# A change to a kernel

A Trainium2 kernel in raw Bass. Each change is traced through the code before it is run; then its result is given, and at the end why.

## The inputs

From the reference program:

~~~python
kernel_name = 'mk_seq_preln_d1_jaxref_r8_f4f777'
_drawn_inputs = setup_inputs
def setup_inputs(seed: int=0):
    np.random.seed(seed)
    _w = jnp.asarray
    def _L0_attn_setup():
        import jax, jax.numpy as jnp
        import numpy as np
        import math
        D = 128
        H = 16
        HEAD_D = D // H
        T = 256
        B = 4
        key = jax.random.key(seed)
        k1, k2, k3 = jax.random.split(key, 3)
        x = jax.random.normal(k1, (B, T, D), dtype=jnp.float32)
        w_attn = jax.random.normal(k2, (D, D + 2 * HEAD_D), dtype=jnp.float32) * (1.0 / math.sqrt(D))
        w_proj = jax.random.normal(k3, (D, D), dtype=jnp.float32) * (1.0 / math.sqrt(D))
        return {'x': x, 'w_attn': w_attn, 'w_proj': w_proj}
    _L0_attn_in = _L0_attn_setup()
    def _L0_ffn_setup():
        import jax, jax.numpy as jnp
        import numpy as np
        DIM = 128
        HEADS = 8
        NUM_EXPERTS = 8192
        NUM_KEYS = 32
        DIM_KEY = 64
        TOPK = 16
        def _rmsnorm(v, g):
            scale = jnp.sqrt(jnp.asarray(v.shape[-1], v.dtype))
            n = jnp.maximum(jnp.linalg.norm(v, axis=-1, keepdims=True), 1e-12)
            return v / n * g * scale
        key = jax.random.key(seed)
        ks = jax.random.split(key, 6)
        B, N = (2, 64)
        x = jax.random.normal(ks[0], (B, N, DIM), dtype=jnp.float32)
        gamma = jnp.ones((DIM,), dtype=jnp.float32)
        wq = jax.random.normal(ks[1], (2 * HEADS * DIM_KEY, DIM), dtype=jnp.float32) * 0.02
        keys = jax.random.normal(ks[2], (HEADS, NUM_KEYS, 2, DIM_KEY), dtype=jnp.float32) * 0.02
        table_down = jax.random.normal(ks[3], (NUM_EXPERTS, DIM), dtype=jnp.float32) * 0.02
        table_up = jax.random.normal(ks[4], (NUM_EXPERTS, DIM), dtype=jnp.float32) * 0.02
        return {'x': x, 'gamma': gamma, 'wq': wq, 'keys': keys, 'table_down': table_down, 'table_up': table_up}
    _L0_ffn_in = _L0_ffn_setup()
    _d = {'L0_attn_x': _L0_attn_in['x'], 'L0_attn_w_attn': _L0_attn_in['w_attn'], 'L0_attn_w_proj': _L0_attn_in['w_proj'], 'L0_ffn_gamma': _L0_ffn_in['gamma'], 'L0_ffn_wq': _L0_ffn_in['wq'], 'L0_ffn_keys': _L0_ffn_in['keys'], 'L0_ffn_table_down': _L0_ffn_in['table_down'], 'L0_ffn_table_up': _L0_ffn_in['table_up']}
    _x0 = _d['L0_attn_x']
    _d['L0_attn_x'] = jax.random.normal(jax.random.fold_in(jax.random.key(seed), 1), (16, 256, 128), dtype=_x0.dtype)
    del _x0
    return _d
def setup_inputs(seed=0):
    import zlib
    import numpy as np
    out = dict(_drawn_inputs(seed))
    spreads = {'L0_ffn_gamma': (1.0, 0.6)}
    factors = {'L0_ffn_wq': 8.0, 'L0_ffn_keys': 8.0, 'L0_ffn_table_down': 8.0, 'L0_ffn_table_up': 8.0}
    for name, (base, spread) in spreads.items():
        noise = np.random.default_rng([zlib.crc32(name.encode()), seed]).standard_normal(out[name].shape)
        drawn = base * np.exp(spread * noise) if base else spread * noise
        out[name] = jnp.asarray(drawn.astype(out[name].dtype))
    for name, factor in factors.items():
        out[name] = (out[name] * factor).astype(out[name].dtype)
    return out
~~~

## The kernel

This version passes the check below. Parts that the changes do not touch are left out, as marked.

~~~python
import concourse.bass as bass
from concourse import mybir
from contextlib import ExitStack
FP32 = mybir.dt.float32
BF16 = mybir.dt.bfloat16
FP16 = mybir.dt.float16
ALU = mybir.AluOpType
ACT = mybir.ActivationFunctionType
AX = mybir.AxisListType
P = 128
BATCHES, T, D = 16, 256, 128
TILES = T // P
H, HD = 16, 8
FH, KEYS, DK = 8, 32, 64
EXPERTS = KEYS * KEYS
CH = EXPERTS // P
TOPK = 16
LISTS = 2 * FH
LN_EPS = 1e-5
MASKED = -float(2 ** 100)
LOWEST = -3.0e38
SIM_PEAK = float(2 ** 15)
Q_PIECE = (0, 0, 0, 1, 1, 2)
K_PIECE = (0, 1, 2, 0, 1, 0)
STACK = len(Q_PIECE) * HD
PAIR_BLOCKS = ((0, 1, 16), (1, 1, 8), (2, 2, 5), (4, 4, 3), (8, 8, 1))
PAIRS = sum(na * nb for _, na, nb in PAIR_BLOCKS)
BANK = 512
MAX_STEPS = 12
BUFS = 3
def later(batch):
    return not isinstance(batch, int) or batch > 0
def held(eng, value):
    return value if isinstance(value, int) else eng.to_reg(value)
def build(nc, x, w_attn, w_proj, gamma, wq, keys, down, up, consts, out):
    ctx = ExitStack()
    with ctx:
        def sb(name, shape, dt=FP32):
            return ctx.enter_context(nc.sbuf_tensor(name, shape, dt))
        raised = {}
        def signal(name, per_batch=1):
            sem = ctx.enter_context(nc.semaphore(name))
            raised[sem] = per_batch
            return sem
        def at(sem, batch, n):
            return batch * raised[sem] + n
        def every(sem, batch):
            return at(sem, batch, raised[sem])
        q_scratch = nc.dram_tensor("q_scratch", (P, 3, T), BF16, kind="Internal").ap()
        SEL = P + 2 * BANK + T
        ident = sb("ident", [P, P])
        cb = sb("cb", [P, SEL], BF16)
        ident_bf = cb[:, 0:P]
        mask_q = cb[:, P:P + BANK].rearrange("p (n k) -> p n k", k=P)
        mask_t = cb[:, P + BANK:P + 2 * BANK].rearrange("p (n k) -> p n k", k=P)
        ones_row = cb[0:1, P + 2 * BANK:SEL]
        ident_h = sb("ident_h", [P, P], FP16)
        sel = sb("sel", [P, EXPERTS], FP16)
        wa = sb("wa", [P, D + 2 * HD])
        wp = sb("wp", [P, D])
        gam = sb("gam", [P, 1])
# ... lines 62 to 73 left out
        qk_rest = sb("qk_rest", [P, 2 * T])
        v_next = sb("v_next", [P, TILES, HD])
        q_stack = sb("q_stack", [STACK + 1, H, T], BF16)
        k_stack = sb("k_stack", [STACK + 1, T], BF16)
        q_ahead = sb("q_ahead", [STACK, H, T], BF16)
        k_ahead = sb("k_ahead", [STACK, T], BF16)
        v_blocks = sb("v_blocks", [P, TILES, 4 * (32 + HD)])
        one_blocks = sb("one_blocks", [P, 4 * (32 + HD)])
        late_scores = sb("late_scores", [P, H, T], BF16)
        halves = [sb("halves", [P, H, TILES, P], BF16)]
# ... lines 84 to 107 left out
        pieces_t = sb("pieces_t", [P, TILES, FH, P], FP16)
        top = sb("top", [P, TILES, LISTS, TOPK])
        left = sb("left", [P, LISTS, KEYS])
        cand = sb("cand", [P, FH, PAIRS])
        cand_left = sb("cand_left", [P, FH, PAIRS])
        best = sb("best", [P, TILES, FH, TOPK])
        size = sb("size", [P, TILES, FH])
        cut = sb("cut", [P, TILES, FH])
        shifted = sb("shifted", [P, TILES, FH, TOPK])
        exps = sb("exps", [P, TILES, FH, TOPK])
        total = sb("total", [P, TILES, FH])
        log_total = sb("log_total", [P, TILES, FH])
        neg_lse = sb("neg_lse", [P, TILES, FH])
        prob = sb("prob", [P, TILES * FH, EXPERTS])
        acc = sb("acc", [P, TILES, EXPERTS])
        act_t = sb("act_t", [P, CH, T])
        gated_t = sb("gated_t", [P, CH, T])
        fin = sb("fin", [P, TILES, D])
        consts_f, wqs, keyt, wkey_sq, all_ones = [
            prob[:, :, :].rearrange("p a b -> p (a b)")[0:rows, end - width:end] for rows, width, end in (
                (P, SEL + EXPERTS, SEL + EXPERTS), (DK, LISTS * D, 6 * EXPERTS), (DK, LISTS * KEYS, 13 * BANK),
                (P, LISTS * KEYS, 14 * BANK), (P, P, 15 * BANK))]
        score = [ctx.enter_context(nc.psum_tensor(f"score{n}", [P, EXPERTS], FP32)) for n in range(BUFS)]
        att = [score[2][:, n * BANK:(n + 1) * BANK] for n in range(2)]
        misc = [ctx.enter_context(nc.psum_tensor(f"misc{n}", [P, BANK], FP32)) for n in range(2)]
        weights_in = signal("weights_in")
        wa_in = signal("wa_in")
        ident_in = signal("ident_in")
        consts_in = signal("consts_in")
        ones_in = signal("ones_in")
        setup_pool = signal("setup_pool", 5)
        setup_dve = signal("setup_dve")
        wkey_made = signal("wkey_made")
        wkey_read = signal("wkey_read")
        setup_done = signal("setup_done", 2)
        x_in = signal("x_in", 16)
        ln1_step = signal("ln1_step", 5)
        rstd1_made = signal("rstd1_made")
        x_centred = signal("x_centred")
        xhat_made = signal("xhat_made")
        xhat_tp = signal("xhat_tp")
        xhat_t_made = signal("xhat_t_made")
        qk_made = signal("qk_made")
        v_made = signal("v_made")
        qk_high = signal("qk_high")
        qk_rest_made = signal("qk_rest_made")
        qk_middle = signal("qk_middle")
# ... lines 155 to 158 left out
        ahead_in = signal("ahead_in", 16 * 2 * len(Q_PIECE))
        max_scores = signal("max_scores", MAX_STEPS)
        max_kept = signal("max_kept", MAX_STEPS)
        max_step = signal("max_step", 6)
        max_tp = signal("max_tp")
        max_t_made = signal("max_t_made")
        max_row_in = signal("max_row_in", 16)
        att_scores = signal("att_scores", MAX_STEPS)
        att_probs = signal("att_probs", MAX_STEPS)
        v_copied = signal("v_copied")
        av_made = signal("av_made")
# ... lines 170 to 189 left out
        KEY_STEPS = 3 * LISTS
        PAIR_STEPS = len(PAIR_BLOCKS) + 1 + 3 * FH + 1
# ... lines 192 to 199 left out
        prob_made = signal("prob_made", TILES * FH)
        prob_masked = signal("prob_masked", TILES * FH)
        acc_added = signal("acc_added", TILES * (FH - 1))
        late_added = signal("late_added", FH - 1)
# ... lines 204 to 211 left out
        def schedule(eng, prologue, iteration):
            prologue()
            iteration(0, d=False, f=True, a=True, m=True, p=True)
            with eng.Fori(1, BATCHES - 3) as i:
                iteration(i, d=True, f=True, a=True, m=True, p=True)
            iteration(BATCHES - 3, d=True, f=True, a=True, m=True, p=False)
            iteration(BATCHES - 2, d=True, f=True, a=True, m=False, p=False)
            iteration(BATCHES - 1, d=True, f=True, a=False, m=False, p=False)
            iteration(BATCHES, d=True, f=False, a=False, m=False, p=False)
        @block.sync
        def _(eng):
            x_v = x.rearrange("b (j p) d -> b p j d", p=P)
            out_v = out.rearrange("b (j p) d -> b p j d", p=P)
            def load_x(b):
                value = held(eng, at(xhat_made, b, 0))
                if later(b):
                    eng.wait_ge(setup_dve, 1)
                    eng.wait_ge(xhat_made, value)
                eng.dma_start(xin[:, :, :], x_v[b]).then_inc(x_in, 16)
            def load_residual(b):
                value = held(eng, at(x2_made, b, 0))
                if later(b):
                    eng.wait_ge(setup_dve, 1)
                    eng.wait_ge(x2_made, value)
                eng.dma_start(xres[:, :, :], x_v[b]).then_inc(xres_in, 16)
            def store_pieces(b):
                value = held(eng, every(qk_high, b))
                read = held(eng, at(stack_in, b, 0))
                eng.wait_ge(qk_high, value)
                eng.wait_ge(qk_middle, value)
                eng.wait_ge(qk_low, value)
                if later(b):
                    eng.wait_ge(stack_in, read)
                    eng.wait_ge(ahead_in, read)
                eng.dma_start(q_scratch, qk_piece[:, :, 0:T]).then_inc(scratch_in, 16)
            def look_ahead(b):
                used = held(eng, at(max_scores, b, 0))
                stored = held(eng, every(scratch_in, b))
                if later(b):
                    eng.wait_ge(max_scores, used)
                for c in range(len(K_PIECE)):
                    eng.dma_start(k_ahead[c * HD:(c + 1) * HD, :],
                                  qk_piece[D - 2 * HD:D - HD, K_PIECE[c], T:2 * T]).then_inc(ahead_in, 16)
                eng.wait_ge(scratch_in, stored)
                view = q_scratch.rearrange("(h d) s t -> s d h t", d=HD)
                for c in range(len(Q_PIECE)):
                    eng.dma_start(q_ahead[c * HD:(c + 1) * HD, :, :], view[Q_PIECE[c]]).then_inc(ahead_in, 16)
            def stack_pieces(b):
                used = held(eng, at(att_scores, b, 0))
                stored = held(eng, every(scratch_in, b))
                if later(b):
                    eng.wait_ge(att_scores, used)
                for c in range(len(K_PIECE)):
                    eng.dma_start(k_stack[c * HD:(c + 1) * HD, :],
                                  qk_piece[D - 2 * HD:D - HD, K_PIECE[c], T:2 * T]).then_inc(stack_in, 16)
                eng.wait_ge(scratch_in, stored)
                view = q_scratch.rearrange("(h d) s t -> s d h t", d=HD)
                for c in range(len(Q_PIECE)):
                    eng.dma_start(q_stack[c * HD:(c + 1) * HD, :, :], view[Q_PIECE[c]]).then_inc(stack_in, 16)
            def place_max_row(b):
                value = held(eng, every(max_t_made, b))
                used = held(eng, at(att_scores, b, 0))
                eng.wait_ge(max_t_made, value)
                if later(b):
                    eng.wait_ge(att_scores, used)
                row = q_stack[STACK:STACK + 1, :, :].rearrange("o h (j t) -> o (h j) t", t=P)
                eng.dma_start(row, max_t[:, :]).then_inc(max_row_in, 16)
            def store(b):
                value = held(eng, every(fin_made, b))
                eng.wait_ge(setup_dve, 1)
                eng.wait_ge(fin_made, value)
                eng.dma_start(out_v[b], fin[:, :, :]).then_inc(out_stored, 16)
            def prologue():
# ... lines 285 to 288 left out
                load_x(1)
                for dst, src in ((wp[:, :], w_proj), (gam[:, :], gamma), (wqs[:, :], wq.rearrange("k l d -> k (l d)")),
                                 (keyt[:, :], keys), (wdt[:, :], down),
                                 (wu[:, :, :], up.rearrange("(c p) d -> p c d", p=P))):
                    eng.dma_start(dst, src).then_inc(weights_in, 16)
                eng.wait_ge(setup_dve, 3)
                eng.dma_start(k_stack[STACK:STACK + 1, :], ones_row).then_inc(ones_in, 16)
# ... lines 296 to 323 left out
        def _(eng):
# ... lines 325 to 337 left out
            def qk_low_piece(b):
                eng.wait_ge(qk_middle, every(qk_middle, b))
                if later(b):
                    eng.wait_ge(stack_in, at(stack_in, b, 0))
                    eng.wait_ge(ahead_in, at(ahead_in, b, 0))
                    eng.wait_ge(scratch_in, at(scratch_in, b, 0))
                eng.tensor_tensor(qk_piece[:, 2, :], qk_rest[:, :], qk_piece[:, 1, :],
                                  ALU.subtract).then_inc(qk_low, 1)
# ... lines 346 to 358 left out
            def sim_low_piece(b, j):
                eng.wait_ge(sim_high, at(sim_high, b, j + 1))
                if later(b):
                    eng.wait_ge(piece_tp, at(piece_tp, b, 0))
                v = sim[:, j, :].rearrange("p (h k) -> p h k", h=FH)
                eng.tensor_tensor(pieces[:, j, :, 1, :], v, pieces[:, j, :, 0, :],
                                  ALU.subtract).then_inc(sim_low, 1)
            def add_head(b, j, h):
                eng.wait_ge(prob_masked, at(prob_masked, b, j * FH + h + 1))
                if h == 1:
                    if later(b):
                        eng.wait_ge(acc_tp, at(acc_tp, b, 0))
                    so_far = prob[:, j * FH, :]
                else:
                    eng.wait_ge(acc_added, at(acc_added, b, j * (FH - 1) + h - 1))
                    so_far = acc[:, j, :]
                eng.tensor_tensor(acc[:, j, :], so_far, prob[:, j * FH + h, :], ALU.add).then_inc(acc_added, 1)
            def prologue():
# ... lines 377 to 380 left out
                eng.wait_ge(setup_pool, 4)
                eng.memset(one_blocks[:, :].rearrange("p (m w) -> p m w", m=4)[:, :, 0:HD],
                           1.0).then_inc(setup_pool, 1)
                make_xhat(0)
# ... lines 385 to 416 left out
        def _(eng):
            def xhat_back(b):
                eng.wait_ge(xhat_tp, every(xhat_tp, b))
                if later(b):
                    eng.wait_ge(v_made, at(v_made, b, 0))
                eng.activation(xhat_t[:, :], misc[0][:, 0:T], ACT.Copy).then_inc(xhat_t_made, 1)
            def qk_high_piece(b):
                eng.wait_ge(qk_made, every(qk_made, b))
                if later(b):
                    eng.wait_ge(stack_in, at(stack_in, b, 0))
                    eng.wait_ge(ahead_in, at(ahead_in, b, 0))
                    eng.wait_ge(scratch_in, at(scratch_in, b, 0))
                eng.activation(qk_piece[:, 0, :], misc[1][:, :], ACT.Copy).then_inc(qk_high, 1)
            def qk_middle_piece(b):
                eng.wait_ge(qk_rest_made, every(qk_rest_made, b))
                eng.activation(qk_piece[:, 1, :], qk_rest[:, :], ACT.Copy).then_inc(qk_middle, 1)
            def v_back(b):
                eng.wait_ge(v_made, every(v_made, b))
                if later(b):
                    eng.wait_ge(v_copied, at(v_copied, b, 0))
                eng.activation(v_next[:, :, :], misc[0][:, 0:TILES * HD].rearrange("p (j e) -> p j e", e=HD),
                               ACT.Copy).then_inc(v_next_made, 1)
            def copy_v(b):
                if later(b):
                    eng.wait_ge(av_made, at(av_made, b, 0))
                else:
                    eng.wait_ge(setup_pool, 5)
                eng.wait_ge(v_next_made, every(v_next_made, b))
                eng.activation(v_blocks[:, :, :].rearrange("p j (m w) -> p j m w", m=4)[:, :, :, 0:HD],
                               v_next[:, :, :].unsqueeze(2).broadcast_to([P, TILES, 4, HD]),
                               ACT.Copy).then_inc(v_copied, 1)
            def max_scores_back(b, u):
                eng.wait_ge(max_scores, at(max_scores, b, u + 1))
                if u == 0 and later(b):
                    eng.wait_ge(max_step, at(max_step, b, 0))
                if u < 4:
                    dst = halves[0][:, 4 * u:4 * u + 4, 0, :]
                    src = att[u % 2][:, :].rearrange("p (h k) -> p h k", h=4)
                else:
                    dst = late_scores[:, 2 * (u - 4):2 * (u - 3), :].rearrange("p h k -> p (h k)")
                    src = att[u % 2][:, :]
                eng.activation(dst, src, ACT.Copy).then_inc(max_kept, 1)
            def max_back(b):
                eng.wait_ge(max_tp, every(max_tp, b))
                if later(b):
                    eng.wait_ge(max_row_in, at(max_row_in, b, 0))
                eng.activation(max_t[:, :], misc[0][0:H * TILES, 0:P], ACT.Copy).then_inc(max_t_made, 1)
            def att_exp(b, u):
                if u == 0 and later(b):
                    eng.wait_ge(av_made, at(av_made, b, 0))
                eng.wait_ge(att_scores, at(att_scores, b, u + 1))
                if u < 8:
                    dst = probs0[:, 2 * u:2 * u + 2, :].rearrange("p h t -> p (h t)")
                else:
                    dst = probs1[:, 4 * (u - 8):4 * (u - 7), :].rearrange("p h t -> p (h t)")
                eng.activation(dst, att[u % 2][:, :], ACT.Exp, scale=float(HD) ** -0.5).then_inc(att_probs, 1)
            def age_x2(b):
                eng.wait_ge(x2_copied, every(x2_copied, b))
                if later(b):
                    eng.wait_ge(fin_made, at(fin_made, b, 0))
                eng.activation(x2_aged[:, :, :], x2_kept[:, :, :], ACT.Copy).then_inc(x2_moved, 1)
            def copy_x2(b):
                eng.wait_ge(x2_made, every(x2_made, b))
                if later(b):
                    eng.wait_ge(x2_moved, at(x2_moved, b, 0))
                eng.activation(x2_kept[:, :, :], x2[:, :, :], ACT.Copy).then_inc(x2_copied, 1)
            def xn_back(b):
                eng.wait_ge(xn_tp, every(xn_tp, b))
                if later(b):
                    eng.wait_ge(hidden, at(hidden, b, 0))
                    eng.wait_ge(sim_made, at(sim_made, b, 0))
                eng.activation(xn_t[:, :], misc[0][:, 0:T], ACT.Copy).then_inc(xn_t_made, 1)
            def sim_back(b, j):
                eng.wait_ge(sim_made, at(sim_made, b, j + 1))
                if later(b):
                    eng.wait_ge(key_step, at(key_step, b, 0))
                    eng.wait_ge(sim_low, at(sim_low, b, 0))
                eng.activation(sim[:, j, :], misc[1 - j][:, :], ACT.Copy).then_inc(sim_kept, 1)
            def sim_high_piece(b, j):
                eng.wait_ge(sim_kept, at(sim_kept, b, j + 1))
                if later(b):
                    eng.wait_ge(piece_tp, at(piece_tp, b, 0))
                v = sim[:, j, :].rearrange("p (h k) -> p h k", h=FH)
                eng.activation(pieces[:, j, :, 0, :], v, ACT.Copy).then_inc(sim_high, 1)
            def pieces_back(b, j):
                eng.wait_ge(piece_tp, at(piece_tp, b, j + 1))
                if later(b):
                    eng.wait_ge(scores_made, at(scores_made, b, 0))
                eng.activation(pieces_t[:, j, :, :].rearrange("p h t -> p (h t)"),
                               misc[j][:, :].bitcast(FP16), ACT.Copy).then_inc(piece_t_made, 1)
            def activate(b, j):
                if j == 0:
                    eng.preload_act_table_set("gelu_and_others")
                eng.wait_ge(hidden, at(hidden, b, j + 1))
                if later(b):
                    eng.wait_ge(gated, at(gated, b - 1, j + 1))
                eng.activation(act_t[:, :, j * P:(j + 1) * P], score[j][:, :].rearrange("p (c t) -> p c t", t=P),
                               ACT.Gelu).then_inc(act_made, 1)
                if j == 1:
                    eng.preload_act_table_set("natural_log_exp_and_others")
            def best_exp(b, j):
                eng.wait_ge(shifted_made, at(shifted_made, b, j + 1))
                if not later(b):
                    eng.wait_ge(unit_step, 6)
                eng.activation(exps[:, j, :, :].rearrange("p h k -> p (h k)"),
                               shifted[:, j, :, :].rearrange("p h k -> p (h k)"), ACT.Exp,
                               scale=unit[:, :]).then_inc(exps_made, 1)
            def log_sum(b, j):
                eng.wait_ge(total_made, at(total_made, b, j + 1))
                eng.activation(log_total[:, j, :], total[:, j, :], ACT.Ln).then_inc(log_made, 1)
            def pair_probs(b, j, h):
                g = j * FH + h
                if h == 0:
                    eng.wait_ge(lse_step, at(lse_step, b, j + 1))
                eng.wait_ge(scores_made, at(scores_made, b, g + 1))
                if later(b):
                    eng.wait_ge(acc_added, at(acc_added, b - 1, j * (FH - 1) + max(h, 1)))
                elif g == 0:
                    eng.wait_ge(setup_dve, 3)
                    eng.wait_ge(norms_made, 1)
                eng.activation(prob[:, g, :], score[g % BUFS][:, :], ACT.Exp, bias=neg_lse[:, j, h:h + 1],
                               scale=unit[:, :]).then_inc(prob_made, 1)
            def prologue():
                eng.preload_act_table_set("natural_log_exp_and_others")
# ... lines 541 to 545 left out
                xhat_back(1)
                for u in range(MAX_STEPS):
                    max_scores_back(0, u)
                qk_high_piece(1)
                v_back(1)
                qk_middle_piece(1)
                max_back(0)
                for u in range(MAX_STEPS):
                    att_exp(0, u)
                xhat_back(2)
                for u in range(MAX_STEPS):
                    max_scores_back(1, u)
                xn_back(0)
# ... lines 559 to 567 left out
            def iteration(i, d, f, a, m, p):
# ... lines 569 to 573 left out
                if a:
                    for u in range(10, MAX_STEPS):
                        att_exp(i + 1, u)
                if f:
# ... lines 578 to 585 left out
                if m:
                    for u in range(6, MAX_STEPS):
                        max_scores_back(i + 2, u)
                    copy_v(i + 2)
# ... lines 590 to 632 left out
        def _(eng):
# ... lines 634 to 647 left out
            def qk_remainder(b):
                eng.wait_ge(qk_high, every(qk_high, b))
                eng.wait_ge(qk_made, every(qk_made, b))
                if later(b):
                    eng.wait_ge(qk_low, at(qk_low, b, 0))
                eng.tensor_tensor(qk_rest[:, :], misc[1][:, :], qk_piece[:, 0, :],
                                  ALU.subtract).then_inc(qk_rest_made, 1)
            def fold_max(b, first, last):
                if first == 0:
                    eng.wait_ge(max_kept, every(max_kept, b))
                    eng.tensor_tensor(halves[0][:, :, 1, :], late_scores[:, :, 0:P], late_scores[:, :, P:T],
                                      ALU.max).then_inc(max_step, 1)
# ... lines 660 to 672 left out
            def make_y(b):
                if later(b):
                    eng.wait_ge(proj_made, at(proj_made, b, 0))
                eng.wait_ge(av_made, every(av_made, b))
                eng.reciprocal(y_t[:, :], misc[0][:, T:2 * T]).then_inc(y_inverse, 1)
                eng.wait_ge(y_inverse, every(y_inverse, b))
                eng.tensor_tensor(y_t[:, :], misc[0][:, 0:T], y_t[:, :], ALU.mult).then_inc(y_t_made, 1)
# ... lines 680 to 725 left out
            def select_pairs(b, j):
# ... lines 727 to 729 left out
                for a0, na, nb in PAIR_BLOCKS:
                    dst = cand[:, :, col:col + na * nb].rearrange("p h (a b) -> p h a b", b=nb)
                    xs = top[:, j, 0:LISTS:2, a0:a0 + na].unsqueeze(3).broadcast_to([P, FH, na, nb])
                    ys = top[:, j, 1:LISTS:2, 0:nb].unsqueeze(2).broadcast_to([P, FH, na, nb])
                    eng.tensor_tensor(dst, xs, ys, ALU.add).then_inc(pair_step, 1)
                    col += na * nb
                ends = top[:, j, :, 0:TOPK:TOPK - 1].rearrange("p (h a) e -> p h a e", a=2)
# ... lines 737 to 761 left out
                eng.tensor_tensor(shifted[:, j, :, :], best[:, j, :, :],
                                  best[:, j, :, 0:1].broadcast_to([P, FH, TOPK]),
                                  ALU.subtract).then_inc(shifted_made, 1)
                eng.scalar_tensor_tensor(cut[:, j, :], size[:, j, :], -float(2 ** -21), best[:, j, :, TOPK - 1],
                                         ALU.mult, ALU.add).then_inc(pair_step, 1)
            def sum_best(b, j):
                eng.wait_ge(exps_made, at(exps_made, b, j + 1))
                eng.tensor_reduce(total[:, j, :], exps[:, j, :, :], AX.X, ALU.add).then_inc(total_made, 1)
            def log_sum_exp(b, j):
                if later(b):
                    eng.wait_ge(prob_made, at(prob_made, b, 0))
                eng.wait_ge(log_made, at(log_made, b, j + 1))
                eng.scalar_tensor_tensor(neg_lse[:, j, :], best[:, j, :, 0], neg_unit[:, :],
                                         log_total[:, j, :], ALU.mult, ALU.subtract).then_inc(lse_step, 1)
            def mask(b, j, h):
                g = j * FH + h
                if h == 0:
                    eng.wait_ge(pair_step, at(pair_step, b, (j + 1) * PAIR_STEPS))
                eng.wait_ge(prob_made, at(prob_made, b, g + 1))
                eng.scalar_tensor_tensor(prob[:, g, :], score[g % BUFS][:, :], cut[:, j, h:h + 1], prob[:, g, :],
                                         ALU.is_ge, ALU.mult).then_inc(prob_masked, 1)
            def add_late_head(h):
                g = FH + h
                eng.wait_ge(prob_masked, at(prob_masked, BATCHES - 1, g + 1))
                if h == 1:
                    eng.wait_ge(acc_tp, at(acc_tp, BATCHES - 1, 0))
                else:
                    eng.wait_ge(late_added, h - 1)
                so_far = prob[:, FH, :] if h == 1 else acc[:, 1, :]
                eng.tensor_tensor(acc[:, 1, :], so_far, prob[:, g, :], ALU.add).then_inc(late_added, 1)
            def gate(b, j):
                eng.wait_ge(act_made, every(act_made, b))
                if later(b):
                    eng.wait_ge(down_made, at(down_made, b, 0))
                eng.wait_ge(acc_tp, at(acc_tp, b, j + 1))
                toks = slice(j * P, (j + 1) * P)
                eng.tensor_tensor(gated_t[:, :, toks], score[j][:, :].rearrange("p (c t) -> p c t", t=P),
                                  act_t[:, :, toks], ALU.mult).then_inc(gated, 1)
            def finish(b):
                eng.wait_ge(down_made, every(down_made, b))
                if isinstance(b, int) and b == BATCHES - 1:
                    residual = x2_kept
                    eng.wait_ge(x2_copied, every(x2_copied, b))
                else:
                    residual = x2_aged
                    eng.wait_ge(x2_moved, every(x2_moved, b))
# ... lines 808 to 812 left out
            def prologue():
# ... lines 814 to 823 left out
                eng.wait_ge(wkey_made, 1)
                eng.tensor_scalar(wkey[:, :], score[0][:, BANK:2 * BANK], gam[:, 0:1], None,
                                  ALU.mult).then_inc(wkey_read, 1)
                eng.wait_ge(wkey_read, 1)
# ... lines 828 to 830 left out
                eng.wait_ge(norms_made, 1)
                eng.tensor_reduce(unit[:, :], score[0][:, 0:BANK], AX.X, ALU.max).then_inc(unit_step, 1)
                eng.wait_ge(unit_step, 2)
                eng.tensor_scalar(unit[:, :], unit[:, :], 1e-30, D / SIM_PEAK ** 2, ALU.max,
# ... lines 835 to 844 left out
            def iteration(i, d, f, a, m, p):
# ... lines 846 to 876 left out
                if f:
# ... lines 878 to 880 left out
                    if not a:
                        mask(i, 1, 1)
                        add_late_head(1)
                    for h in range(1 if a else 2, FH):
                        mask(i, 1, h)
                        if not a:
                            add_late_head(h)
                        if d and h == 4:
                            finish(i - 1)
                elif d:
                    finish(i - 1)
            schedule(eng, prologue, iteration)
        @block.tensor
        def _(eng):
            def fold_keys():
                eng.wait_ge(weights_in, 6 * 16)
                for l in range(LISTS):
                    ins = eng.matmul(score[0][:, BANK + l * KEYS:BANK + (l + 1) * KEYS], wqs[:, l * D:(l + 1) * D],
                                     keyt[:, l * KEYS:(l + 1) * KEYS], start=True, stop=True)
                ins.then_inc(wkey_made, 1)
            def two_transposes(bank, src, sig):
                for j in range(TILES):
                    ins = eng.transpose(bank[:, j * P:(j + 1) * P], src[:, j, :], ident[:, :])
                ins.then_inc(sig, 1)
            def xhat_transpose(b, reader, of_batch):
                eng.wait_ge(xhat_made, every(xhat_made, b))
                eng.wait_ge(reader, every(reader, of_batch))
                two_transposes(misc[0], xhat, xhat_tp)
            def project_qkv(b, reader, of_batch):
                eng.wait_ge(xhat_t_made, every(xhat_t_made, b))
                eng.wait_ge(reader, every(reader, of_batch))
                eng.matmul(misc[1][:, 0:T], wa[:, 0:D], xhat_t[:, :], start=True, stop=True)
                eng.matmul(misc[1][:, T:2 * T], wa[:, 2 * HD:D + 2 * HD], xhat_t[:, :],
                           start=True, stop=True).then_inc(qk_made, 1)
                for j in range(TILES):
                    ins = eng.matmul(misc[0][:, j * HD:(j + 1) * HD], xhat_t[:, j * P:(j + 1) * P],
                                     wa[:, D + HD:D + 2 * HD], start=True, stop=True)
                ins.then_inc(v_made, 1)
            def scores_for_max(b, u):
                if u == 0:
                    if later(b):
                        eng.wait_ge(att_probs, at(att_probs, b, 0))
                    eng.wait_ge(ahead_in, every(ahead_in, b))
                elif u > 1:
                    eng.wait_ge(max_kept, at(max_kept, b, u - 1))
                bank = att[u % 2]
                nh, nk, h0, j = (4, P, 4 * u, 0) if u < 4 else (2, T, 2 * (u - 4), 1)
                for n in range(nh):
                    eng.matmul(bank[:, n * nk:(n + 1) * nk], q_ahead[:, h0 + n, j * P:(j + 1) * P],
                               k_ahead[:, 0:nk], start=n == 0, stop=False)
                late = bank[:, :].rearrange("p (n k) -> p n k", k=nk)[:, :, nk - P:nk]
                ins = eng.matmul(late, ident_bf, mask_q[:, 0:nh, :], start=False, stop=True)
                ins.then_inc(max_scores, 1)
            def max_transpose(b, reader, of_batch):
                eng.wait_ge(max_step, every(max_step, b))
                eng.wait_ge(reader, every(reader, of_batch))
                eng.transpose(misc[0][0:H * TILES, 0:P], neg_max[:, :, :].rearrange("p h j -> p (h j)"),
                              ident[:, :]).then_inc(max_tp, 1)
            def scores_for_probs(b, u):
                if u == 0:
                    eng.wait_ge(stack_in, every(stack_in, b))
                    eng.wait_ge(max_row_in, every(max_row_in, b))
                    if not later(b):
                        eng.wait_ge(ones_in, 16)
                    if isinstance(b, int) and b < 2:
                        eng.wait_ge(max_kept, every(max_kept, b))
                    else:
                        eng.wait_ge(prob_masked, at(prob_masked, b - 2, TILES * FH - 1))
                elif u > 1:
                    eng.wait_ge(att_probs, at(att_probs, b, u - 1))
                bank = att[u % 2]
                if u < 8:
                    nq, k, q = T, k_stack[:, 0:P], q_stack[:, 2 * u:2 * u + 2, :]
                else:
                    nq, k, q = P, k_stack[:, P:T], q_stack[:, 4 * (u - 8):4 * (u - 7), P:T]
                eng.matmul(bank[:, :], k, q, start=True, stop=False)
                early = bank[:, :].rearrange("p (n t) -> p n t", t=nq)[:, :, 0:P]
                eng.matmul(early, ident_bf, mask_t[:, 0:BANK // nq, :], start=False, stop=True).then_inc(att_scores, 1)
            def weigh_values(b, j, reader, of_batch):
                if j == 0:
                    eng.wait_ge(v_copied, every(v_copied, b))
                    eng.wait_ge(reader, every(reader, of_batch))
                    eng.wait_ge(att_probs, at(att_probs, b, 8))
                else:
                    eng.wait_ge(att_probs, every(att_probs, b))
                for m in range(4):
                    for n in range(2):
                        for g in range(4):
                            block = (one_blocks[:, :] if n else v_blocks[:, j, :])[:, 32 * m:32 * m + 32]
                            rows = misc[0][32 * g:32 * g + 32, n * T:(n + 1) * T]
                            if j == 0:
                                eng.matmul(rows, block, probs0[:, 4 * g + m, :], start=m + n == 0, stop=False)
                            else:
                                ins = eng.matmul(rows[:, P:T], block, probs1[:, 4 * g + m, :], start=False,
                                                 stop=m + n == 4)
                if j == 1:
                    ins.then_inc(av_made, 1)
            def project_y(b, reader, of_batch):
                eng.wait_ge(y_t_made, every(y_t_made, b))
                eng.wait_ge(reader, every(reader, of_batch))
                for j in range(TILES):
                    ins = eng.matmul(misc[1][:, j * D:(j + 1) * D], y_t[:, j * P:(j + 1) * P], wp[:, :],
                                     start=True, stop=True)
                ins.then_inc(proj_made, 1)
            def xn_transpose(b, reader, of_batch):
                eng.wait_ge(xn_made, every(xn_made, b))
                eng.wait_ge(reader, every(reader, of_batch))
                two_transposes(misc[0], xn, xn_tp)
            def key_scores(b, j, reader, of_batch):
                eng.wait_ge(reader, every(reader, of_batch))
                eng.wait_ge(xn_t_made, every(xn_t_made, b))
                eng.matmul(misc[1 - j][:, :], xn_t[:, j * P:(j + 1) * P], wkey[:, :],
                           start=True, stop=True).then_inc(sim_made, 1)
            def hidden_units(b, j):
                if later(b):
                    eng.wait_ge(gated, at(gated, b - 1, j + 1))
                for c in range(CH):
                    ins = eng.matmul(score[j][:, c * P:(c + 1) * P], wdt[:, c * P:(c + 1) * P],
                                     xn_t[:, j * P:(j + 1) * P], start=True, stop=True)
                ins.then_inc(hidden, 1)
            def piece_transposes(b, j, reader, of_batch):
                eng.wait_ge(sim_kept, every(sim_kept, b))
                eng.wait_ge(reader, every(reader, of_batch))
                eng.wait_ge(sim_low, at(sim_low, b, j + 1))
                dst = misc[j][:, :].bitcast(FP16)
                for h in range(FH):
                    ins = eng.transpose(dst[:, h * P:(h + 1) * P],
                                        pieces[:, j, h, :, :].rearrange("p s k -> p (s k)"), ident_h[:, :])
                ins.then_inc(piece_tp, 1)
            def pair_scores(b, j, h, a, m):
                g = j * FH + h
                if h == 0:
                    eng.wait_ge(piece_t_made, at(piece_t_made, b, j + 1))
                if g < 2:
                    eng.wait_ge(act_made, at(act_made, b, g + 1))
                elif g == 2 and m:
                    eng.wait_ge(max_kept, every(max_kept, b + 2))
                elif g == 2 and a:
                    eng.wait_ge(att_probs, every(att_probs, b + 1))
                elif g == 2:
                    eng.wait_ge(prob_masked, at(prob_masked, b - 1, TILES * FH - 1))
                else:
                    eng.wait_ge(prob_masked, at(prob_masked, b, g - 2))
                for half in range(2):
                    cols = slice(half * BANK, (half + 1) * BANK)
                    ins = eng.matmul(score[g % BUFS][:, cols], pieces_t[:, j, h, :], sel[:, cols],
                                     start=True, stop=True)
                ins.then_inc(scores_made, 1)
            def acc_transposes(b, j):
                eng.wait_ge(prob_masked, every(prob_masked, b))
                if j == 1 and isinstance(b, int) and b == BATCHES - 1:
                    eng.wait_ge(late_added, FH - 1)
                else:
                    eng.wait_ge(acc_added, at(acc_added, b, (FH - 1) * (j + 1)))
                for c in range(CH):
                    ins = eng.transpose(score[j][:, c * P:(c + 1) * P], acc[:, j, c * P:(c + 1) * P], ident[:, :])
                ins.then_inc(acc_tp, 1)
            def expert_output(b, j, chunks, reader, of_batch):
                if j == 0 and chunks[0] == 0:
                    eng.wait_ge(reader, every(reader, of_batch))
                eng.wait_ge(gated, at(gated, b, j + 1))
                for c in chunks:
                    ins = eng.matmul(misc[1][:, j * D:(j + 1) * D], gated_t[:, c, j * P:(j + 1) * P],
                                     wu[:, c, :], start=c == 0, stop=c == CH - 1)
                if chunks[-1] == CH - 1:
                    ins.then_inc(down_made, 1)
            def prologue():
                eng.wait_ge(ident_in, 16)
                xhat_transpose(0, setup_pool, 0)
                eng.wait_ge(wa_in, 16)
                project_qkv(0, xhat_t_made, 0)
                xhat_transpose(1, v_next_made, 0)
                eng.wait_ge(setup_dve, 3)
                for u in range(MAX_STEPS):
                    scores_for_max(0, u)
                project_qkv(1, qk_rest_made, 0)
                fold_keys()
                max_transpose(0, v_next_made, 1)
                eng.wait_ge(unit_step, 1)
                eng.matmul(score[0][:, 0:BANK], all_ones[:, :], wkey_sq[:, :], start=True,
                           stop=True).then_inc(norms_made, 1)
                for u in range(MAX_STEPS):
                    scores_for_probs(0, u)
                xhat_transpose(2, max_t_made, 0)
                weigh_values(0, 0, xhat_t_made, 2)
                weigh_values(0, 1, xhat_t_made, 2)
                for u in range(4):
                    scores_for_max(1, u)
                project_y(0, qk_rest_made, 1)
                eng.wait_ge(setup_done, 2)
                for u in range(4, MAX_STEPS):
                    scores_for_max(1, u)
                xn_transpose(0, y_t_made, 0)
                key_scores(0, 0, x2_made, 0)
                key_scores(0, 1, xn_t_made, 0)
                eng.wait_ge(sim_kept, every(sim_kept, 0))
                project_qkv(2, v_copied, 1)
                max_transpose(1, v_next_made, 2)
            def iteration(i, d, f, a, m, p):
                if a:
                    for u in range(6):
                        scores_for_probs(i + 1, u)
                if d:
                    acc_transposes(i - 1, 0)
                if a:
                    for u in range(6, 8):
                        scores_for_probs(i + 1, u)
                if f:
                    if isinstance(i, int) and i == BATCHES - 1:
                        piece_transposes(i, 0, sim_kept, i)
                    else:
                        piece_transposes(i, 0, max_t_made, i + 1)
                if a:
                    for u in range(8, 10):
                        scores_for_probs(i + 1, u)
                if f:
                    if isinstance(i, int) and i < 2:
                        piece_transposes(i, 1, qk_rest_made, i + 2)
                    else:
                        piece_transposes(i, 1, fin_made, i - 2)
                if a:
                    for u in range(10, MAX_STEPS):
                        scores_for_probs(i + 1, u)
                if m:
                    for u in range(6):
                        scores_for_max(i + 2, u)
                if a:
                    weigh_values(i + 1, 0, piece_t_made, i)
                    weigh_values(i + 1, 1, piece_t_made, i)
                if m:
                    for u in range(6, MAX_STEPS):
                        scores_for_max(i + 2, u)
                if d:
                    acc_transposes(i - 1, 1)
                if f:
                    hidden_units(i, 0)
                if a:
                    project_y(i + 1, piece_t_made, i)
                if f:
                    hidden_units(i, 1)
                if a:
                    xn_transpose(i + 1, y_t_made, i + 1)
                if f:
                    pair_scores(i, 0, 0, a, m)
                if a:
                    key_scores(i + 1, 0, x2_made, i + 1)
                    key_scores(i + 1, 1, xn_t_made, i + 1)
                if f:
                    pair_scores(i, 0, 1, a, m)
                    pair_scores(i, 0, 2, a, m)
                if p:
                    xhat_transpose(i + 3, sim_kept, i + 1)
                if f:
                    pair_scores(i, 0, 3, a, m)
                    pair_scores(i, 0, 4, a, m)
                if p:
                    project_qkv(i + 3, sim_kept, i + 1)
# ... lines 1138 to 1140 left out
                if m:
                    if p:
                        max_transpose(i + 2, v_next_made, i + 3)
                    else:
                        max_transpose(i + 2, sim_kept, i + 1)
                if d:
                    if p:
                        reader, of_batch = qk_rest_made, i + 3
                    elif a:
                        reader, of_batch = sim_kept, i + 1
                    elif f:
                        reader, of_batch = piece_t_made, i
                    else:
                        reader, of_batch = fin_made, i - 2
                for n in range(4):
                    if f:
                        pair_scores(i, 1, n, a, m)
                    if d:
                        expert_output(i - 1, n // 2, range(4 * (n % 2), 4 * (n % 2) + 4), reader, of_batch)
                if f:
                    for h in range(4, FH):
                        pair_scores(i, 1, h, a, m)
            schedule(eng, prologue, iteration)
def constants():
    import numpy as np
    eye = np.eye(P, dtype=np.float32)
    q, k = np.arange(P)[:, None], np.arange(P)[None, :]
    tri = np.where(k > q, np.float32(MASKED), np.float32(0))
    masks = [np.tile(tri, (1, 4)), np.tile(tri.T, (1, 4))]
    pair = np.arange(EXPERTS)
    spread = np.concatenate([(np.arange(KEYS)[:, None] == pair // KEYS),
                             (np.arange(KEYS)[:, None] == pair % KEYS)]).astype(np.float32)
    return np.hstack([eye] + masks + [np.ones((P, T), np.float32), np.vstack([spread, spread])])
def kernel(L0_attn_x, L0_attn_w_attn, L0_attn_w_proj, L0_ffn_gamma, L0_ffn_wq, L0_ffn_keys,
# ... lines 1175 to 1191 left out
    args = [nc.dram_tensor(n, a.shape, mybir.dt.from_np(a.dtype), kind="ExternalInput").ap()
            for n, a in arrays.items()]
    out = nc.dram_tensor("out", (BATCHES, T, D), FP32, kind="ExternalOutput").ap()
# ... lines 1195 to 1198 left out
~~~

## The check

Each version is built for the chip and then run in the instruction-level simulator with its race detector on. The run must end, and the outputs must be finite and agree with the reference within bounds. A version can fail by a data race, a semaphore race, a deadlock, NaN or inf, wrong values, a read of memory that it has not written, or a refusal by the build. The simulator fills memory that was never written with NaN and refuses most reads of bytes that still belong to an earlier tile.

## Change 1, to the kernel above

~~~diff
--- before.py
+++ after.py
@@ -27,6 +27,7 @@
 PAIRS = sum(na * nb for _, na, nb in PAIR_BLOCKS)
 BANK = 512
 MAX_STEPS = 12
+ATT_BANKS = 4
 BUFS = 3
 def later(batch):
     return not isinstance(batch, int) or batch > 0
@@ -128,7 +129,7 @@
                 (P, SEL + EXPERTS, SEL + EXPERTS), (DK, LISTS * D, 6 * EXPERTS), (DK, LISTS * KEYS, 13 * BANK),
                 (P, LISTS * KEYS, 14 * BANK), (P, P, 15 * BANK))]
         score = [ctx.enter_context(nc.psum_tensor(f"score{n}", [P, EXPERTS], FP32)) for n in range(BUFS)]
-        att = [score[2][:, n * BANK:(n + 1) * BANK] for n in range(2)]
+        att = [score[2 - n // 2][:, (n % 2) * BANK:(n % 2 + 1) * BANK] for n in range(ATT_BANKS)]
         misc = [ctx.enter_context(nc.psum_tensor(f"misc{n}", [P, BANK], FP32)) for n in range(2)]
         weights_in = signal("weights_in")
         wa_in = signal("wa_in")
@@ -451,10 +452,10 @@
                     eng.wait_ge(max_step, at(max_step, b, 0))
                 if u < 4:
                     dst = halves[0][:, 4 * u:4 * u + 4, 0, :]
-                    src = att[u % 2][:, :].rearrange("p (h k) -> p h k", h=4)
+                    src = att[u % ATT_BANKS][:, :].rearrange("p (h k) -> p h k", h=4)
                 else:
                     dst = late_scores[:, 2 * (u - 4):2 * (u - 3), :].rearrange("p h k -> p (h k)")
-                    src = att[u % 2][:, :]
+                    src = att[u % ATT_BANKS][:, :]
                 eng.activation(dst, src, ACT.Copy).then_inc(max_kept, 1)
             def max_back(b):
                 eng.wait_ge(max_tp, every(max_tp, b))
@@ -469,7 +470,7 @@
                     dst = probs0[:, 2 * u:2 * u + 2, :].rearrange("p h t -> p (h t)")
                 else:
                     dst = probs1[:, 4 * (u - 8):4 * (u - 7), :].rearrange("p h t -> p (h t)")
-                eng.activation(dst, att[u % 2][:, :], ACT.Exp, scale=float(HD) ** -0.5).then_inc(att_probs, 1)
+                eng.activation(dst, att[u % ATT_BANKS][:, :], ACT.Exp, scale=float(HD) ** -0.5).then_inc(att_probs, 1)
             def age_x2(b):
                 eng.wait_ge(x2_copied, every(x2_copied, b))
                 if later(b):
@@ -918,12 +919,12 @@
                 ins.then_inc(v_made, 1)
             def scores_for_max(b, u):
                 if u == 0:
-                    if later(b):
-                        eng.wait_ge(att_probs, at(att_probs, b, 0))
                     eng.wait_ge(ahead_in, every(ahead_in, b))
-                elif u > 1:
-                    eng.wait_ge(max_kept, at(max_kept, b, u - 1))
-                bank = att[u % 2]
+                if u >= ATT_BANKS:
+                    eng.wait_ge(max_kept, at(max_kept, b, u - ATT_BANKS + 1))
+                elif later(b):
+                    eng.wait_ge(att_probs, at(att_probs, b - 1, MAX_STEPS - ATT_BANKS + u + 1))
+                bank = att[u % ATT_BANKS]
                 nh, nk, h0, j = (4, P, 4 * u, 0) if u < 4 else (2, T, 2 * (u - 4), 1)
                 for n in range(nh):
                     eng.matmul(bank[:, n * nk:(n + 1) * nk], q_ahead[:, h0 + n, j * P:(j + 1) * P],
@@ -946,9 +947,9 @@
                         eng.wait_ge(max_kept, every(max_kept, b))
                     else:
                         eng.wait_ge(prob_masked, at(prob_masked, b - 2, TILES * FH - 1))
-                elif u > 1:
-                    eng.wait_ge(att_probs, at(att_probs, b, u - 1))
-                bank = att[u % 2]
+                elif u >= ATT_BANKS:
+                    eng.wait_ge(att_probs, at(att_probs, b, u - ATT_BANKS + 1))
+                bank = att[u % ATT_BANKS]
                 if u < 8:
                     nq, k, q = T, k_stack[:, 0:P], q_stack[:, 2 * u:2 * u + 2, :]
                 else:
@@ -1026,7 +1027,9 @@
                     ins = eng.matmul(score[g % BUFS][:, cols], pieces_t[:, j, h, :], sel[:, cols],
                                      start=True, stop=True)
                 ins.then_inc(scores_made, 1)
-            def acc_transposes(b, j):
+            def acc_transposes(b, j, reader, of_batch):
+                if j == 1:
+                    eng.wait_ge(reader, every(reader, of_batch))
                 eng.wait_ge(prob_masked, every(prob_masked, b))
                 if j == 1 and isinstance(b, int) and b == BATCHES - 1:
                     eng.wait_ge(late_added, FH - 1)
@@ -1081,7 +1084,7 @@
                     for u in range(6):
                         scores_for_probs(i + 1, u)
                 if d:
-                    acc_transposes(i - 1, 0)
+                    acc_transposes(i - 1, 0, prob_masked, i - 1)
                 if a:
                     for u in range(6, 8):
                         scores_for_probs(i + 1, u)
@@ -1111,7 +1114,12 @@
                     for u in range(6, MAX_STEPS):
                         scores_for_max(i + 2, u)
                 if d:
-                    acc_transposes(i - 1, 1)
+                    if m:
+                        acc_transposes(i - 1, 1, max_kept, i + 2)
+                    elif a:
+                        acc_transposes(i - 1, 1, att_probs, i + 1)
+                    else:
+                        acc_transposes(i - 1, 1, prob_masked, i - 1)
                 if f:
                     hidden_units(i, 0)
                 if a:
~~~

### Trace

1. Hunks in diff order.
- `ATT_BANKS = 4` is a new constant.
- `att` grows from two banks to four. att[0] and att[1] are the low and high banks of score[2]; att[2] and att[3] are those of score[1].
- `max_scores_back` and `att_exp` (ScalarE) read `att[u % ATT_BANKS]`.
- `scores_for_max` gets new slot waits on `max_kept` and `att_probs`, and the new index.
- `scores_for_probs` gets a wait distance of four on `att_probs`, and the new index.
- `acc_transposes` takes a reader, waited on only for j == 1.
- The j=0 call passes `prob_masked, i - 1`.
- The j=1 call passes `max_kept, i + 2`, `att_probs, i + 1` or `prob_masked, i - 1`.

2. Are the new banks legal? For n = 0..3, `2 - n // 2` gives 2, 2, 1, 1 and `n % 2` gives 0, 1, 0, 1. Each slice is 512 fp32, one 2 KiB bank. PSUM allocation is unchanged: three score tensors of two banks plus two misc banks make eight. The Trainium skill's PSUM page limits a matmul output to one bank, and that holds. Each group's first matmul has start set and the second adds the mask in the same bank, so two groups never share a bank. TensorE writes and ScalarE reads are legal there.

3. Do the four-slot waits match within one phase? `scores_for_max` u=4 waits `max_kept` b*12+1, so slot 0 of u=0 has been read. u=7 waits 4 and u=11 waits 8, which frees slot 3 of u=7. `scores_for_probs` u=4 waits `att_probs` 1 and u=11 waits 8. ScalarE runs its calls in order and each increments by one on completion, so the thresholds are exact.

4. Does the max phase start safely over the probs phase? For later b, u=0..3 waits `at(att_probs, b - 1, MAX_STEPS - ATT_BANKS + u + 1)`, which is 9, 10, 11, 12 of batch b-1. Slot u was last used by probs step 8+u, whose read is count 9+u. In the prologue, `scores_for_max(1, 0)` waits 9 and u=3 waits 12. In the loop, b = i+2 follows probs of i+1, the right batch. For b=0 there is no earlier user of score[1] or score[2]: the printed prologue uses of other score tensors by `fold_keys` and the norms matmul name score[0]. This closes.

5. Does the probs phase start safely over score[1]? For b < 2 it waits all twelve `max_kept` of b, which covers all four slots. For b >= 2 it waits `prob_masked` at (b-2)*16+15, heads 0 to 14. The last users are g=13 in score[1] and g=14 in score[2], both masked by then. g=15 sits in score[0], which attention does not use. The max phase of the same b was read earlier, since `pair_scores` g=2 in the prior iteration waited `max_kept` for it. Closed.

6. Which other TensorE writers reach score[1] after attention in an iteration? They are `acc_transposes(i - 1, 1)`, `hidden_units(i, 1)` and the pair scores with g%3 == 1. For a middle trip, i=5: scores_for_max(7, 0..11) run, then `acc_transposes(4, 1, max_kept, 7)` waits 8*12 = 96, so all readers of att[2] and att[3] are done before the write. `hidden_units(5, 1)` then waits `gated` at (4, 2). For i=14, m is false and the wait is on `att_probs` of batch 15, the last attention user. For i=15 and i=16 no attention runs. These trips close.

7. Can the added wait deadlock? ScalarE's printed loop runs `max_scores_back(i + 2, 6..11)` needing only the scores TensorE issued before the acc transposes. Before the change u=11 already needed `max_kept` 10 before any `hidden_units`, so ScalarE already had to be inside that contiguous loop before that point. Nothing printed makes steps 10 and 11 depend on `acc_tp`.

8. What happens on the first trip, i=0? `iteration(0, d=False, ...)` skips `acc_transposes`, and with it the only new guard on score[1] for the writers that come after attention. TensorE runs `scores_for_max(2, u)` for u=6..11. Step 10 writes att[2] (score[1] low) after `max_kept` 24+7; step 11 writes att[3] (score[1] high) after 24+8. Neither waits for its own readers. Then come `hidden_units(0, 0)`, `project_y(1, ...)` and `hidden_units(0, 1)`.

`hidden_units` has `if later(b): eng.wait_ge(gated, ...)`; b is the integer 0, so there is no wait. Its eight matmuls write `score[1]`, columns 0..1023, both banks, while `max_scores_back(2, 10)` and `(2, 11)` read them on ScalarE.

9. Does `project_y(1)` supply the order by chance? It waits `y_t_made` of 1 and `piece_t_made` of 0. `piece_t_made` of 0 was already waited on by `weigh_values(1, ...)`, before steps 6..11 were issued, so it cannot cover them. `y_t_made` of 1 comes from `make_y(1)` on VectorE, which waits `proj_made` and `av_made`; `av_made` of 1 was incremented before step 6. Neither carries `max_kept` of 2.

Only VectorE queue order could, if a `fold_max(2, 0, ...)`, which waits all of `max_kept`, stood ahead of `make_y(1)`. That VectorE iteration order is in left-out lines. In the prologue TensorE runs `project_y(0)` before `scores_for_max(1, 4..11)`, so there `make_y` must precede the fold; the iteration is not shown.

10. Does a later wait repair it? `pair_scores` g=2 waits `max_kept` of 2, but it comes after `hidden_units(0, 1)`. `activate(0, 1)` follows the hidden write. The PSUM page says a TensorE write beside a ScalarE read in one bank and quadrant is a collision and that the hardware does not arbitrate. In the printed lines no wait orders the pair.

11. Weighing: steady trips and the tail close, while trip 0 leaves score[1] without an order between the max-score readers and `hidden_units(0, 1)`. The one way out is an unseen VectorE order. No deadlock or value fault is met earlier. The forecast is a data race in PSUM on score[1] during iteration 0.

Verdict before the run: it fails with a data race (chance of passing: 17 in 100).

### Result

The version failed with a data race.

~~~text
PsumBankConflict: PSUM bank conflict (core 0): PE WRITE(score1) and the earlier Activation READ(score1) both use PSUM bank 2, partitions 0-31, and nothing orders them: the earlier instruction is Activation instruction #83 and engine PE is only synchronized with Activation instructions through #80.
Prior Instruction I-926 : ACT Activation wait:S[max_scores]>=35 out=[dt.bfloat16@late_scores_set+3072:[[4096, 128], [1, 512]]] in=[dt.float32@score1_set:[[1024, 128], [1, 512]], 0, 1, 0] func=ActivationFunctionType.Copy  update:S[max_kept]++1
Current Instruction I-3913 :  PE Matmult out=[dt.float32@score1_set:[[1024, 128], [1, 128]]] in=[dt.float32@xn_t_set+128:[[256, 128], [1, 128]], dt.float32@wdt_set:[[1024, 128], [1, 128]]] start_tensor_calc=True stop_tensor_calc=True tile_size=(128, 128) tile_position=(0, 0) 
~~~

## Trying a fix

Step 8 found this fault. The ScalarE read `max_scores`>=35 is `max_scores_back(2, 10)`, Activation #83; the wait for `max_kept` 32 reaches only step 7, #80. The PE write is `hidden_units(0, 1)`. It needs `max_kept` 36, which trip 0 lacks.

~~~diff
--- before.py
+++ after.py
@@ -996,4 +996,6 @@
                 if later(b):
                     eng.wait_ge(gated, at(gated, b - 1, j + 1))
+                elif j == 1:
+                    eng.wait_ge(max_kept, every(max_kept, b + 2))
                 for c in range(CH):
                     ins = eng.matmul(score[j][:, c * P:(c + 1) * P], wdt[:, c * P:(c + 1) * P],
~~~

Trip 0 now waits for 36 on `max_kept` before its first write to `score[1]`, so steps 10 and 11 are both read. Later trips already wait in `acc_transposes`. The risk is a deadlock: all twelve scores are issued by then, and `max_scores_back` 6 to 11 is one loop that step 11 already needed entered. Left-out lines could hide a second fault, but the printed slot counts close, so a pass is likely. Chance of passing: 90 in 100.

The patched version passed the check.

The run confirms that 36 on `max_kept` before `hidden_units(0, 1)` is enough and that no deadlock follows; the patched version was not run on a chip. Two phrases of the try are too broad. Attention itself writes `score[1]` earlier in trip 0, so the new wait stands before the first `hidden_units` write there, not before the trip's first write. Trip 0 also had a wait for 36 already, but only after that write, in `pair_scores` at g = 2. The patch cures the fault: `elif j == 1` leaves the `score[0]` half alone, since attention does not use it. It gives up the overlap of that first-trip write with the last max-score reads and keeps all four slots.

## Why change 1 failed

The rule comes from the message, and the PSUM page of the Trainium skill agrees: a TensorE write and a ScalarE read in one bank and quadrant at once collide, and the read mostly returns wrong data. Before the change attention stayed in `score[2]`, whose next writer in iteration 0, `pair_scores` at g = 2, waits for all of `max_kept`. Results on a chip could be wrong where the two overlap, or where the write comes before the read, since both use the same columns (not run).

The trace in hindsight. The forecast was right, for the right cause, and step 8 decided it. Recounted, its thresholds 24+7 and 24+8, the 96 of step 6 and the 15 heads of step 5 hold. One detail of step 2 is false: the mask is the second matmul of a group only in `scores_for_probs`; in `scores_for_max` it follows four or two score matmuls, of which only the first has `start` set. The groups still fill one bank each, so the forecast does not depend on it.

Step 9 left one doubt, a VectorE order in left-out lines that might have put `fold_max(2, 0, ...)` ahead of `make_y(1)`. The message settles it: TensorE's order after ScalarE stops short of the last reads, so `project_y` brought no such order. Step 7's freedom from deadlock rested partly on unseen ScalarE lines; the patched version, which keeps that wait, supports it.

To carry over. When a buffer rotation is widened into a PSUM tensor that others write, list every later writer of that tensor and check its waits on the first trip too, where a flag such as `d=False` or a `later(b)` test drops the guard.
